# A change to a kernel

A Trainium2 kernel in raw Bass. Each change is traced through the code before it is run; then its result is given, and at the end why.

## The inputs

The reference program's inputs, by name, type and shape:

~~~text
x: float32 [12500, 128]
src: int32 [200000]
dst: int32 [200000]
edge_weight: float32 [200000]
L0_gnn_W: float32 [1, 128]
L1_gnn_W_n: float32 [4, 128, 64]
L1_gnn_a_src: float32 [4, 64]
L1_gnn_a_dst: float32 [4, 64]
L1_gnn_mlp_W1: float32 [256, 256]
L1_gnn_mlp_b1: float32 [256]
L1_gnn_mlp_W2: float32 [256, 128]
L1_gnn_mlp_b2: float32 [128]
L2_gnn_W: float32 [128, 128]
L2_gnn_b: float32 [128]
L3_gnn_We1: float32 [257, 128]
L3_gnn_be1: float32 [128]
L3_gnn_We2: float32 [128, 128]
L3_gnn_be2: float32 [128]
L3_gnn_Wu1: float32 [256, 128]
L3_gnn_bu1: float32 [128]
L3_gnn_Wu2: float32 [128, 128]
L3_gnn_bu2: float32 [128]
L3_gnn_gamma: float32 [128]
L3_gnn_beta: float32 [128]
~~~

## The kernel

This version passes the check below. Parts that the changes do not touch are left out, as marked.

~~~python
from contextlib import ExitStack
import concourse.bass as bass
from concourse import mybir
F32 = mybir.dt.float32
BF16 = mybir.dt.bfloat16
I32 = mybir.dt.int32
U8 = mybir.dt.uint8
ALU = mybir.AluOpType
ACT = mybir.ActivationFunctionType
AX = mybir.AxisListType
P = 128
N = 12500
F = 128
E = 200000
H = 4
DH = 64
NT = -(-N // P)
NP = NT * P
NLAST = N - (NT - 1) * P
NB = 16
EB = NB * P
B = -(-E // EB)
ELAST = E - (B - 1) * EB
PAD_NODE = NP - 1
RANKS = N + 4 * P + 4
TILES = -(-E // P)
GR = -(-TILES // 4)
SIZE = [min(4, TILES - 4 * g) for g in range(GR)]
QB, BASE, REL = 64, 32, 0
DRANKS = NP + 2 * P
# ... lines 31 to 42 stand in the diff
    return eng.tensor_scalar(out, iota, index, weight, ALU.is_equal, ALU.mult)
def prog(nc, a, out, stop=99, debug=False):
    kind = "ExternalOutput" if debug else "Internal"
    def dram(name, shape, dt):
        return nc.dram_tensor(name, shape, dt, kind=kind).ap()
    wcol_d = dram("wcol_d", (P, B * NB), F32)
    pen_d = dram("pen_d", (B * NB, P + 1), F32)
    rowpen_d = dram("rowpen_d", (2, B, NB), F32)
    lrrow_d = dram("lrrow_d", (B, EB), U8)
    base_d = dram("base_d", (B, NB), I32)
    rel_d = dram("rel_d", (B, NB), I32)
    qbase_d = dram("qbase_d", (B, NB // 4), I32)
    t0_d = dram("t0_d", (NP, W0), F32)
    t1_d = dram("t1_d", (NP, W1), F32)
    t2_d = dram("t2_d", (NP, F), F32)
    t3_d = dram("t3_d", (NP, F), F32)
    xp_d = dram("xp_d", (DRANKS, XR), F32)
    bd_d = dram("bd_d", (DRANKS, F), F32)
    deg_d = dram("deg_d", (NT, 3, P), BF16)
    far_d = dram("far_d", (sum(map(len, FETCHED)), P), I32)
    lrn_d = dram("lrn_d", (NT, P), BF16)
    with ExitStack() as top:
        def sb(name, shape, dt=F32, ctx=top):
            return ctx.enter_context(nc.sbuf_tensor(name, shape, dt))
        iota = sb("iota", [P, P])
        iotap = sb("iotap", [P, 1])
        ident = sb("ident", [P, P])
        ones = sb("ones", [P, P])
        eps = sb("eps", [P, 1])
        gout, dinv, dn = sb("gout", [P, NT], I32), sb("dinv", [P, NT]), sb("dn", [P, NT, 2])
        idx = sb("idx", [P, B, NB])
        lr = sb("lr", [P, B, NB], BF16)
        regs = sb("regs", [P, B * NB], I32)
        s_far = [top.enter_context(nc.semaphore(f"s_far{i}")) for i in range(DEEP)]
        first = top.enter_context(ExitStack())
        lrf = sb("lrf", [P, B, NB], F32, first)
        wn, vs = sb("wn", [P, H, DH], F32, first), sb("vs", [P, 2 * H], F32, first)
        wb = sb("wb", [P, F], F32, first)
        num = dict(grank=sb("grank", [P, NT], I32, first), gnode=sb("gnode", [P, NT], I32, first), degn=sb("degn", [P, NT], F32, first),
                   rb=sb("rb", [1, NT], I32, first))
        hi = sb("hi", [P, B, NB], F32, first)
        lo = sb("lo", [P, B, NB], F32, first)
        s_g = [top.enter_context(nc.semaphore(f"s_ring{i}")) for i in range(RING)]
        s_in = [top.enter_context(nc.semaphore(f"s_in{i}")) for i in range(3)]
        consts = dict(s_g=s_g, landed=[0] * RING, s_in=s_in, come=[0] * 3, s_far=s_far, far=[0] * DEEP, iota=iota, iotap=iotap, ident=ident, ones=ones, eps=eps,
# ... lines 88 to 120 left out
        w = {n: sb(f"w_{n}", shape, dt) for n, shape, dt in (
# ... lines 122 to 125 left out
        edge_light(nc, sb, "sum", t2_d, big, dict(consts, dn=dn, w=w, a=a), d)
# ... lines 127 to 129 left out
        edge_light(nc, sb, "mlp", t3_d, big, dict(consts, bet=w["bet"], crow=a["L3_gnn_We1"][2 * F:2 * F + 1, :]), dict(d, dst=bd_d))
        node3(nc, sb, big, gout, w, consts, a, d, out)
def prepare(nc, sb, acc, rows, wn, vs, c, a, d):
    ident, iota, iotap, ones, idx, lr, regs, lrf, hi, lo, wb = (
        c[n] for n in ("ident", "iota", "iotap", "ones", "idx", "lr", "regs", "lrf", "hi", "lo", "wb"))
# ... lines 135 to 138 left out
    with ExitStack() as ctx:
        def s(name, shape, dt=F32):
            return sb(name, shape, dt, ctx)
# ... lines 142 to 237 left out
        def _(e):
            e.wait_ge(s_src, 48)
            e.dma_start(wb[:, :], a["L0_gnn_W"][0:1, :].broadcast_to([P, F])).then_inc(s_x[0], 16)
# ... lines 241 to 255 left out
            for row, n in ((REL, "rel"), (BASE, "base"), (QB, "qbase")):
                x = d[n].rearrange("(o b) t -> o (b t)", o=1)
                e.dma_start(regs[row:row + 1, 0:x.shape[1]], x).then_inc(s_rb, 16)
            e.wait_ge(s_rb, 112)
        @block.tensor
        def _(e):
            e.wait_ge(s_made, CONST)
            e.wait_ge(s_made, SRCF)
            for q in range(QT):
                if q >= 2:
                    e.wait_ge(s_idx, q - 1)
                for j in range(4):
                    t = 4 * q + j
                    last = e.transpose(ti[q % 2][:, j, 0:B], srcf[:, t * P:(t + 1) * P], ident[0:B, 0:B])
# ... lines 270 to 275 left out
            for k in range(4 * QT):
# ... lines 277 to 287 left out
                for j in range(4):
                    t = 4 * q + j
                    last = e.transpose(tp[k % 2][:, j, 0:B], (wrow, hif, lof, rel)[m][:, t * P:(t + 1) * P], ident[0:B, 0:B])
                last.then_inc(s_tp, 1)
        @block.vector
        def _(e):
# ... lines 294 to 307 left out
            one_hot(e, ident[:, :], iota[:, :], iotap[:, 0:1])
# ... lines 309 to 329 left out
            e.tensor_tensor_scan(cum, start, zp.broadcast_to([B, EB]), 0.0, ALU.add, ALU.max)
# ... lines 331 to 339 left out
            e.tensor_tensor(rel.rearrange("b (t e) -> b t e", e=P), ct, c0.unsqueeze(2).broadcast_to([B, NB, P]), ALU.subtract)
# ... lines 341 to 352 left out
            e.tensor_tensor(ri[:, :].rearrange("b (q j) -> b q j", j=4), bq,
                            bq[:, :, 0:1].broadcast_to([B, QT, 4]), ALU.subtract)
            e.drain().then_inc(s_made, 1)
            def score(x, n):
                e.tensor_tensor(xw[:, 0:n, :], x[:, :, 0:F], wbp.unsqueeze(1).broadcast_to([P, n, F]), ALU.mult)
# ... lines 358 to 364 left out
                x, t, n = slot(k)
                e.wait_ge(s_x[k % 4], 16 * (k // 4 + 1 + (k % 4 < 2)))
                score(x, n).then_inc(s_sc, 1)
            score(tail, 1).then_inc(s_sc, 1)
            e.wait_ge(s_off, 1)
            e.tensor_copy(vs[:, :], pv[:, :])
            e.wait_ge(s_ev, 4 * QT)
            for x in (lrf, hi):
                e.memset(x[64:P, B - 1, ELAST // P:ELAST // P + 1], 200.0)
                e.memset(x[:, B - 1, ELAST // P + 1:NB], 200.0)
            e.drain()
            e.tensor_copy(lr[:, :, :], lrf[:, :, :])
            for q in range(4):
                e.wait_ge(c["s_g"][q], 16 * 16)
                score(flat[:, 16 * q:16 * q + 16, :], 16)
    for i, n in enumerate((3, 7, 3)):
        c["come"][i] += 16 * n
def dump(nc, src, dst):
    with nc.semaphore("s_dump" + dst.tensor.name) as s, nc.Block() as block:
        @block.sync
        def _(e):
            e.dma_start(dst, src).then_inc(s, 16)
            e.wait_ge(s, 16)
def load_values(nc, engine, ap, most):
    _, v = nc.values_load_multi_w_load_instructions(ap, engines=(engine,), min_val=0, max_val=most,
                                                    skip_runtime_bounds_check_because="no rank is above N")
    return v
def edge_light(nc, sb, mode, table, acc, c, d):
    mlp = mode == "mlp"
    NR, NS, ND, NW = RING, 4, 4, 2
    PE, DVE, SP = mybir.EngineType.PE, mybir.EngineType.DVE, mybir.EngineType.SP
    NQ = NB // 4
    with ExitStack() as ctx:
        def s(name, shape, dt=F32):
            return sb(f"{name}_{mode}", shape, dt, ctx)
        def ps(name, shape):
            return ctx.enter_context(nc.psum_tensor(f"{name}_{mode}", shape, F32))
        def sem(name):
            return ctx.enter_context(nc.semaphore(f"{name}_{mode}"))
        rows = s("rows", [P, NR, 4, F])
        idx, lr, regs = c["idx"], c["lr"], c["regs"]
        lanes = ([], FETCHED[1]) if mlp else FETCHED
        lane = {t: (q, k) for q, tiles in enumerate(lanes) for k, t in enumerate(tiles)}
        S = s("S", [P, NS, 4, P])
# ... lines 409 to 414 stand in the diff
            crowb = s("crowb", [P, F])
            dw = s("dw", [P, ND, 4, F])
            ST = s("ST", [P, 2, 4, P])
            pre = [ps(f"pre{i}", [P, 4, P]) for i in range(2)]
            s_base = sem("s_base")
            s_edge = [sem(f"s_edge{i}") for i in range(NW)]
            s_dw = [sem(f"s_dw{i}") for i in range(ND)]
            s_st, s_ex, s_pre, s_gelu = sem("s_st"), sem("s_ex"), sem("s_pre"), sem("s_gelu")
        else:
            we2, we2T = s("we2", [P, F]), s("we2T", [P, F])
            be2, be9, betc, buc = s("be2", [P, 1]), s("be9", [P, 9]), s("betc", [P, 1]), s("buc", [P, 1])
            bu2, be3 = s("bu2", [3, F]), s("be3", [3, F])
            v9, v9r, v9p = s("v9", [9, F]), s("v9r", [9, F]), s("v9p", [9, 3, F], BF16)
            mask, degf, deg = s("mask", [9, 6]), s("degf", [NT, P]), s("deg", [NT, 3, P], BF16)
            pw = ps("pw", [P, 4, P])
            s_w, s_dd, s_p, s_pv = sem("s_w"), sem("s_dd"), sem("s_p"), sem("s_pv")
            many = [len(tiles) for tiles in lanes]
            fcol, fidx = s("fcol", [P, sum(many)]), s("fidx", [sum(many), P], I32)
            px = ps("px", [P, P])
            s_fx = sem("s_fx")
        flist = c["flist"]
        frow = [s(f"frow{q}", [P, DEEP, F]) for q in range(2)]
        s_far, before = [c["s_in"], c["s_far"]], [list(c["come"]), list(c["far"])]
        s_g, landed = c["s_g"], list(c["landed"])
        s_init, s_S, s_mm, s_add = sem("s_init"), sem("s_S"), sem("s_mm"), sem("s_add")
        block = ctx.enter_context(nc.Block(no_gpsimd_drain=True))
        def near(g):
            return sum(4 * g + j not in lane for j in range(SIZE[g]))
        byte = table.rearrange("n f -> (n f)").bitcast(U8).rearrange("(o x) -> o x", o=1)
        def rows_of(e, engine, q, k, p, n):
            r0 = load_values(nc, engine, flist[32 * q:32 * q + 1, k * P + p:k * P + p + n], N * F * 4)
            for i in range(n):
                e.dma_start(frow[q][p + i:p + i + 1, k % DEEP, :].bitcast(U8), byte[:, bass.ds(r0[i], F * 4)]
                            ).then_inc(s_far[q][k % DEEP], 16)
        def fetch(e, engine, q):
            for k, t in enumerate(lanes[q]):
                if k >= DEEP:
                    e.wait_ge(s_mm, lanes[q][k - DEEP] // 4 + 1)
                for p in range(0, P, 16):
                    rows_of(e, engine, q, k, p, 16)
        def gathered(g):
            return s_g[g % NR], landed[g % NR] + 16 * sum(near(k) for k in range(g % NR, g + 1, NR))
        def windows(g):
            return s_dw[g % ND], 16 * sum(SIZE[k] for k in range(g % ND, g + 1, ND))
        @block.sync
        def _(e):
            if not mlp:
                a, wt = c["a"], c["w"]
                row = lambda n, k: a[n].rearrange("(o f) -> o f", o=1).broadcast_to([k, F])
# ... lines 464 to 483 left out
                listed = 16 + 16 * sum(n > 0 for n in many)
# ... lines 485 to 490 left out
            e.dma_start(crowb[:, :], c["crow"].broadcast_to([P, F])).then_inc(s_base, 16)
            e.dma_start(w[:, :, :].rearrange("p b t -> p (b t)"), d["wcol"]).then_inc(s_base, 16)
            for g in range(GR):
                b, q = divmod(g, NQ)
                if q == 0:
                    if b >= NW:
                        e.wait_ge(s_ex, (b - NW + 1) * NQ)
                    e.dma_start(lrb[:, b % NW, :], d["lrrow"][b:b + 1, :].broadcast_to([P, EB])).then_inc(s_edge[b % NW], 16)
# ... lines 499 to 504 left out
        def _(e):
            for g in range(GR):
# ... lines 507 to 516 left out
        if not mlp and many[1]:
# ... lines 518 to 521 left out
        if mlp:
            @block.scalar
            def _(e):
                for g in range(GR):
# ... lines 526 to 532 left out
        def _(e):
            e.wait_ge(s_init, 1)
            if not mlp:
                e.wait_ge(s_fx, 1)
                e.transpose(px[0:sum(many), :], fcol[:, :], c["ident"][:, :]).then_inc(s_fx, 1)
                wt = c["w"]
                e.wait_ge(s_w, 16 * 14)
                e.transpose(pw[:, 0, :], we2[:, :], c["ident"][:, :])
                e.transpose(pw[0:NT, 3, :], c["dn"][:, :, 0], c["ident"][:, :]).then_inc(s_p, 1)
                e.wait_ge(s_pv, 1)
                e.matmul(pw[:, 1, :], we2T[:, :], wt["wu"][:, 1, :], start=True, stop=True)
                e.matmul(pw[0:9, 2, :], be9[:, :], wt["wu"][:, 1, :], start=True, stop=True).then_inc(s_p, 1)
                e.wait_ge(s_pv, 2)
                e.matmul(pw[:, 0, 0:1], wt["wu"][:, 0, :], betc[:, :], start=True, stop=True).then_inc(s_p, 1)
            def expand(g):
                sw, nw = windows(g)
                e.wait_ge(sw, nw)
                if g >= 2:
                    e.wait_ge(s_pre, g - 1)
                e.wait_ge(s_st, g + 1)
                for j in range(SIZE[g]):
                    last = e.matmul(pre[g % 2][:, j, :], ST[:, g % 2, j, :], dw[:, g % ND, j, :], start=True, stop=True)
                last.then_inc(s_ex, 1)
            def place(g, r0):
                if g >= 2:
                    e.wait_ge(s_add, g - 1)
                e.matmul(pn[g % 2][:, :], zb[:, 0:P], zb[:, :], start=True, stop=False)
                e.wait_ge(s_S, g + 1)
                if mlp:
                    e.wait_ge(s_gelu, g + 1)
                else:
                    sg, ng = gathered(g)
                    e.wait_ge(sg, ng)
                for j in range(SIZE[g]):
                    x = rows[:, g % NR, j, :]
                    if not mlp and 4 * g + j in lane:
                        n, k = lane[4 * g + j]
                        e.wait_ge(s_far[n][k % DEEP], before[n][k % DEEP] + 16 * P * (k // DEEP + 1))
                        x = frow[n][:, k % DEEP, :]
                    last = e.matmul(pn[g % 2][:, bass.ds(r0[j], P)], x, S[:, g % NS, j, :],
                                    start=False, stop=(j == SIZE[g] - 1))
                last.then_inc(s_mm, 1)
            lag = 1 if mlp else 0
            if mlp:
                expand(0)
            for i in range(GR + lag):
                g = i - lag
                if mlp and i + 1 < GR:
                    expand(i + 1)
                if g < 0:
                    continue
                b, q = divmod(g, NQ)
# ... lines 585 to 590 stand in the diff
            if mlp:
                e.wait_ge(s_base, 32)
                e.tensor_copy(iop[:, 1, :], crowb[:, :])
                e.tensor_copy(iop[:, 2, :], c["bet"][:, :])
            e.memset(zb[:, :], 0.0)
            e.drain().then_inc(s_init, 1)
            if not mlp:
                for q in range(2 if many[1] else 1):
                    f0, f1 = q * many[0], q * many[0] + many[q]
                    b0 = lanes[q][0] // NB
                    e.tensor_scalar(fcol[:, f0:f1], idx[:, b0:b0 + APART * (many[q] - 1) + 1:APART, NB - 1].bitcast(I32), float(F * 4), None, ALU.mult)
                e.drain().then_inc(s_fx, 1)
                e.wait_ge(s_fx, 2)
                e.tensor_copy(fidx[:, :], px[0:sum(many), :])
                e.drain().then_inc(s_fx, 1)
                wt = c["w"]
                e.wait_ge(s_w, 16 * 14)
                e.tensor_copy(be9[:, :], be2[:, :].broadcast_to([P, 9]))
                e.wait_ge(s_p, 1)
                e.tensor_copy(we2T[:, :], pw[:, 0, :])
                e.tensor_copy(degf[:, :], pw[0:NT, 3, :])
                e.drain().then_inc(s_pv, 1)
                e.memset(wt["one3"][:, :], 1.0)
                p9 = c["iotap"][0:9, 0:1]
                e.tensor_scalar(mask[:, 0:1], p9, 3.0, None, ALU.is_lt)
                e.tensor_scalar(mask[:, 2:3], p9, 6.0, None, ALU.is_ge)
                for i in range(3):
                    e.tensor_scalar(mask[:, 3 + i:4 + i], p9, float(i), None, ALU.is_equal)
                e.drain()
                e.tensor_tensor(mask[:, 1:2], mask[:, 0:1], mask[:, 2:3], ALU.add)
                e.drain()
                e.tensor_scalar(mask[:, 1:2], mask[:, 1:2], -1.0, 1.0, ALU.mult, ALU.add)
                e.wait_ge(s_p, 2)
                e.tensor_copy(wt["V"][:, :], pw[:, 1, :])
                e.tensor_copy(v9[:, :], pw[0:9, 2, :])
                e.drain().then_inc(s_pv, 1)
                def parts(x, out, n):
                    for i in range(3):
                        e.tensor_copy(out[:, i, :], x)
                        e.drain()
                        if i < 2:
                            e.tensor_tensor(x, x, out[:, i, :], ALU.subtract)
                            e.drain()
# ... lines 634 to 662 left out
            def hot(g):
# ... lines 664 to 667 left out
                e.tensor_tensor(S[:, g % NS, 0:n, :], iop[:, 0, :].unsqueeze(1).broadcast_to([P, n, P]),
                                lr[:, b, 4 * q:4 * q + n].unsqueeze(2).broadcast_to([P, n, P]),
# ... lines 670 to 686 left out
            def add(g, r0):
# ... lines 688 to 690 left out
                e.tensor_tensor(w, w, pn[g % 2][:, :], ALU.add).then_inc(s_add, 1)
            def shift(u):
                t, n = unit(u)
                v = acc[:, 0, t * P:(t + n) * P].rearrange("p (t f) -> p t f", f=F)
                e.tensor_tensor(v, v, iop[:, 2, :].unsqueeze(1).broadcast_to([P, n, F]), ALU.add)
            lag = 2 if mlp else 1
            if mlp:
# ... lines 698 to 700 left out
            for i in range(GR + lag):
                if i + 1 < GR:
                    hot(i + 1)
                if mlp and i < GR:
                    finish(i)
                if mlp and i + 2 < GR:
                    spread(i + 2)
                if mlp and i % 15 == 8 and i // 15 < UNITS:
# ... lines 709 to 712 left out
                if g % 16 == 0:
                    most = min(16, GR - g)
# ... lines 715 to 717 left out
    for k in range(0 if mlp else len(FETCHED[0])):
# ... lines 719 to 721 left out
    for g in range(GR):
        c["landed"][g % NR] += 16 * sum(4 * g + j not in FETCHED[1] + ([] if mlp else FETCHED[0]) for j in range(SIZE[g]))
CHAIN = ("score", "scoreT", "scan1", "row1", "scanI", "col1", "scan2", "row2", "scanJ", "col2", "scan3", "exp",
         "sum1", "row3", "scanT", "col3", "sum2", "row4", "scanK", "col4", "norm", "wT", "wc")
def edge_soft(nc, sb, heads, table, acc, hist, c, d):
    gat = heads > 1
    GB, last_sizes = (8, [7]) if gat else (16, [8, 8, 8, 5, 5, 5])
    TB = 4 * GB
    sizes = [GB] * ((GR - sum(last_sizes)) // GB) + last_sizes
    NBAT = len(sizes)
    first = [sum(sizes[:b]) for b in range(NBAT)]
    batch = [b for b in range(NBAT) for _ in range(sizes[b])]
    assert len(batch) == GR
    blocks = 2 if gat else 1
    wid = H * DH if gat else F
    width = W1 if gat else W0
    NR, NS, LB = 2 * GB, 2 if gat else 4, 8
    AHEAD = NR - 2
    STEPS, ROOT = 6, 28
    count = [TB if gat else min(4 * n, TILES - 4 * f) for f, n in zip(first, sizes)]
    fetched = [min(4 * n, TILES - 4 * f) for f, n in zip(first, sizes)]
    PE, DVE, SP = mybir.EngineType.PE, mybir.EngineType.DVE, mybir.EngineType.SP
    ident, ones, idx, lr, regs = c["ident"], c["ones"], c["idx"], c["lr"] if heads > 1 else c["lrf"], c["regs"]
    with ExitStack() as ctx:
        def s(name, shape, dt=F32):
            return sb(f"{name}_h{heads}", shape, dt, ctx)
        def ps(name, shape):
            return ctx.enter_context(nc.psum_tensor(f"{name}_h{heads}", shape, F32))
        def sem(name):
            return ctx.enter_context(nc.semaphore(f"{name}_h{heads}"))
        rows = s("rows", [P, NR, 4, width]) if gat else c["rows"]
        early = 0 if gat else GX
        S = s("S", [P, NS, 4, P])
        zb = s("zb", [P, 512], BF16)
        pen = s("pen", [P, 2, P + 1])
        cap = s("cap", [P, P + 1])
        sc = s("sc", [P, TB, heads])
        f, g1, wr = s("f", [P, P]), s("g1", [P, P]), s("wr", [P, P])
        col = s("col", [P, 1])
        alpha = s("alpha", [P, blocks])
        wc = s("wc", [P, 2, TB * heads])
        al = s("al", [1, heads])
        line = s("line", [1, TB * heads])
        class Line:
            def __init__(self, n):
                k = n + 1
                self.k = k
                self.R, self.I, self.RB, self.J, self.T, self.cap = (
                    s(f"{x}{n}", [1, heads * k]) for x in ("R", "I", "RB", "J", "T", "cr"))
                self.pen = [s(f"rp{n}_{i}", [1, 2, heads, k]) for i in range(2)]
            def part(self, x, i, j):
                return x[:, :].rearrange("o (h k) -> o h k", h=heads)[:, :, i:j]
        sized = {n: Line(n) for n in sorted(set(count), reverse=True)}
        whole, lines = sized[TB], [sized[n] for n in count]
        def row_pen(b):
            return lines[b].pen[b % 2]
        pn = [ps(f"pn{i}", [P, blocks, 512]) for i in range(2)]
        iop = ps("iop", [P, P + 1])
# ... lines 780 to 785 stand in the diff
            ST = s("ST", [P, 2, 4, P], BF16)
            ex = ps("ex", [P, TB, 3, H])
            dn, dinv, gout = c["dn"], c["dinv"], c["gout"]
            s_dn, s_sq = sem("s_dn"), sem("s_sq")
            s_lrb, s_dw = [sem(f"s_lrb{i}") for i in range(2)], [sem(f"s_dw{i}") for i in range(4)]
            s_st, s_ex, s_scv = sem("s_st"), sem("s_ex"), sem("s_scv")
        else:
            ho, lo = s("ho", [P, 2, 4, NT], BF16), s("lo1", [P, 2, 4, P], BF16)
            xw = s("xw", [P, 4 * (GX - GB), F])
            s_zero = sem("s_zero")
            HEAD, NUMBER = 44, GR - sum(last_sizes)
            cnt, ne, cum, local, pos, away, node, ntri = (s(n, [NT, P]) for n in
                                                          ("cnt", "ne", "cum", "local", "pos", "away", "node", "ntri"))
            lrh, off = s("lrh", [NT, P], BF16), s("off", [NT, 2])
            nump = ps("np", [P, 512])
            s_ho, s_hm, s_num, s_off, s_lrn = (sem(n) for n in ("s_ho", "s_hm", "s_num", "s_off", "s_lrn"))
        s_gb = [sem(f"s_gb{i}") for i in range(2)]
        s_pen = [sem(f"s_pen{i}") for i in range(2)]
        s_init, s_chain, s_S, s_sca, s_mm, s_add = (sem(n) for n in ("s_init", "s_chain", "s_S", "s_sca", "s_mm", "s_add"))
        block = ctx.enter_context(nc.Block(no_gpsimd_drain=True))
        def at(b, name):
            return b * len(CHAIN) + CHAIN.index(name) + 1
        def signal(b):
            return c["s_g"][b - NBAT] if NBAT - b < len(last_sizes) else s_gb[b % 2]
        def landed(b):
            if NBAT - b < len(last_sizes):
                return signal(b), c["landed"][b - NBAT] + 16 * fetched[b]
            own = [fetched[k] if gat else max(0, fetched[k] - max(0, 4 * GX - 4 * first[k])) for k in range(b % 2, b + 1, 2)]
            return signal(b), 16 * sum(own)
        def own_tiles(g):
            return 1 if gat else 0
        def stages(i):
            b = 0 if i < 0 else batch[i] + 1 if i < GR else NBAT
            if b == NBAT:
                return []
            span = min(STEPS, sizes[b - 1] if b else STEPS)
            k = i - (first[b] - span)
            return [(b, step) for step in range(k * STEPS // span, (k + 1) * STEPS // span)] if k >= 0 else []
        def counted(i):
            return [] if gat or i < 0 else [g for g in ((2 * i, 2 * i + 1) if i < HEAD else (i + HEAD,)) if g < GR]
        @block.sync
        def _(e):
            for b in range(NBAT):
                n, have, t0 = count[b], fetched[b], 4 * first[b]
                if gat:
                    for k in range(0, have, LB):
# ... lines 832 to 835 left out
                        e.dma_start(lrb[:, m % 2, :], d["lrrow"].rearrange("(o b) e -> o (b e)", o=1)[:, m * LB * P:(m + 1) * LB * P]
                                    .broadcast_to([P, LB * P])).then_inc(s_lrb[m % 2], 16)
# ... lines 838 to 853 left out
                if gat and b == 1:
# ... lines 855 to 860 left out
        def _(e):
            for g in range(early, GR):
# ... lines 863 to 870 left out
        def _(e):
# ... lines 872 to 889 left out
            def scale(g):
# ... lines 891 to 893 left out
                for j in range(SIZE[g] - own_tiles(g)):
                    t = 4 * (g - first[b]) + j
                    for h in range(heads):
                        v = rows[:, g % NR, j, h * DH:(h + 1) * DH] if gat else rows[:, g % NR, j, 0:F]
                        last = e.activation(v, v, ACT.Copy, scale=wc[:, b % 2, t * heads + h:t * heads + h + 1])
                last.then_inc(s_sca, 1)
            for i in range(-STEPS, GR):
                if gat and i == ROOT:
                    e.wait_ge(s_dn, 16)
                    e.activation(dinv[:, :], dn[:, :, 0], ACT.Sqrt, bias=ones[:, 0:1]).then_inc(s_sq, 1)
                for b, step in stages(i):
                    if step == 0:
                        caps(b)
                    if step == 0 and b == 0 and not gat:
# ... lines 908 to 916 left out
                if 0 <= i + 1 < GR:
                    scale(i + 1)
        @block.tensor
        def _(e):
# ... lines 921 to 923 left out
            def turn(b, after, out, x):
                e.wait_ge(s_chain, at(b, after))
                n = x.shape[0]
                e.transpose(out, x, ident[0:n, 0:n]).then_inc(s_chain, 1)
            def chain_mid(b, step):
                n = count[b] * heads
                entries = lines[b].I[:, 0:n] if not gat else line[:, 0:n]
                later = lines[b].J[:, 1:n + 1] if not gat else line[:, 0:n]
                if step == 0:
                    turn(b, "score", scT[0:n, :], sc[:, :, :].rearrange("p t h -> p (t h)")[:, 0:n])
                if step == 1:
                    turn(b, "scanI", cp[0:n, :], entries)
                if step == 2:
                    turn(b, "scanJ", cp[0:n, :], later)
                if step == 3:
                    turn(b, "sum1", rp[:, 0:n], f[0:n, P - 1:P])
                if step == 4:
                    turn(b, "sum2", rp[:, 0:n], g1[0:n, 0:1])
                if step == 5:
                    turn(b, "norm", wp[:, b % 2, 0:n], wr[0:n, :])
            def chain_end(b, step):
                n = count[b] * heads
                if step == 0:
                    turn(b, "scan1", rp[:, 0:n], f[0:n, P - 1:P])
                if step == 1:
                    turn(b, "scan2", rp[:, 0:n], g1[0:n, 0:1])
                if step == 3:
                    turn(b, "scanT", cp[0:n, :], lines[b].T[:, 0:n] if not gat else line[:, 0:n])
                if step == 4:
                    e.wait_ge(s_chain, at(b, "scanK"))
                    if not gat:
                        e.matmul(ap, ones[0:1, :], al[:, :], start=True, stop=True)
                    else:
                        for k in range(2):
                            e.matmul(ap[k * DH:(k + 1) * DH, :], ones[0:1, 0:DH], al[:, k:heads:2], start=True, stop=True)
                    turn(b, "scanK", cp[0:n, :], lines[b].J[:, 1:n + 1] if not gat else line[:, 0:n])
            def expand(g):
                b = batch[g]
                if g == first[b] and b > 0:
                    e.wait_ge(s_chain, at(b - 1, "score"))
                m = 4 * g // LB
                if 4 * g % LB == 0:
                    e.wait_ge(s_dw[m % 4], 16 * sum(min(LB, TILES - k * LB) for k in range(m % 4, m + 1, 4)))
                e.wait_ge(s_st, g + 1)
                for j in range(SIZE[g]):
                    t = 4 * (g - first[b]) + j
                    last = e.matmul(ex[:, t, :, :].rearrange("p k h -> p (k h)"), ST[:, g % 2, j, :], dw[:, b % 2, t, :].bitcast(BF16),
                                    start=True, stop=True)
                last.then_inc(s_ex, 1)
            def clear(g):
                if g >= 2:
                    e.wait_ge(s_add, g - 1)
                for k in range(blocks):
                    e.matmul(pn[g % 2][:, k, :], zb[:, 0:P], zb[:, :], start=True, stop=False)
                e.wait_ge(s_S, g + 1)
                e.wait_ge(s_sca, g + 1)
                if gat:
                    e.wait_ge(s_scv, g + 1)
            def place(g, j, r0):
                last_tile = j == SIZE[g] - 1
                for k in range(blocks):
                    last = e.matmul(pn[g % 2][:, k, bass.ds(r0, P)], rows[:, g % NR, j, k * P:(k + 1) * P],
                                    S[:, g % NS, j, :], start=False, stop=last_tile)
                if last_tile:
                    last.then_inc(s_mm, 1)
            def tally(g):
                e.wait_ge(s_ho, g + 1)
                for j in range(SIZE[g]):
                    last = e.matmul(hist[:, :], ho[:, g % 2, j, :], lo[:, g % 2, j, :], start=False, stop=False)
                last.then_inc(s_hm, 1)
            def number():
                e.matmul(hist[:, :], zb[:, 0:NT], zb[:, 0:P], start=False, stop=True).then_inc(s_hm, 1)
                e.wait_ge(s_num, 1)
                last = cum[:, P - 1:P]
                e.matmul(nump[0:1, 0:NT], last, ntri[:, 0:NT], start=True, stop=True)
                e.matmul(nump[0:NT, P:P + 1], ntri[:, 0:NT], last, start=True, stop=True)
                e.matmul(nump[0:NT, P + 1:P + 2], ones[0:NT, 0:NT], last, start=True, stop=True).then_inc(s_off, 1)
                e.wait_ge(s_num, 3)
                for k, t in enumerate((cnt, pos, node)):
                    last = e.transpose(nump[:, P + 8 + k * NT:P + 8 + (k + 1) * NT], t[:, :], ident[0:NT, 0:NT])
                last.then_inc(s_off, 1)
            for i in range(-AHEAD if gat else -STEPS, GR):
                todo = stages(i)
                for g in counted(i - 1):
                    tally(g)
                if i >= 0:
                    if i % 4 == 0:
                        most = min(16, TILES - 4 * i)
                        r0 = load_values(nc, PE, regs[REL:REL + 1, 4 * i:4 * i + most], 3 * P)
                    clear(i)
                    for j in range(min(2, SIZE[i])):
                        place(i, j, r0[4 * (i % 4) + j])
                for k, (b, step) in enumerate(todo):
                    chain_mid(b, step)
                    if k < len(todo) - 1:
                        chain_end(b, step)
                if i >= 0:
                    for j in range(2, SIZE[i]):
                        place(i, j, r0[4 * (i % 4) + j])
                for b, step in todo[-1:]:
                    chain_end(b, step)
                if hist is not None and i == NUMBER:
# ... lines 1026 to 1031 stand in the diff
            e.tensor_copy(iop[:, P:P + 1], c["iotap"][:, 0:1])
            e.memset(zb[:, :], 0.0)
            if gat:
                e.memset(acc[:, :, :], 0.0)
            e.memset(whole.I[:, :], -BIG)
            e.memset(whole.T[:, :], 0.0)
            for L in sized.values():
                e.memset(L.RB[:, :], -BIG)
                for t in L.pen:
                    e.memset(t[:, :, :, :], -BIG)
            e.drain().then_inc(s_init, 1)
            def from_row(L, x, i, n):
                return e.tensor_copy(L.part(x, i, i + n), rp[:, 0:n * heads].rearrange("o (t h) -> o h t", h=heads))
            def to_line(L, x, i, n, last):
                if not gat:
                    return last
                e.drain()
                return e.tensor_copy(line[:, 0:n * heads].rearrange("o (t h) -> o h t", h=heads), L.part(x, i, i + n))
            def forward(L, out, x, bound, start, op):
                return e.tensor_tensor_scan(out[:, :], bound, x[:, :], start, ALU.min, op)
            def backward(L, b, out, x):
                return e.tensor_tensor_scan(out[:, ::-1], row_pen(b)[:, 1, :, :].rearrange("o h k -> o (h k)")[:, ::-1],
                                            x[:, ::-1], -BIG, ALU.min, ALU.max)
            def scan_back(b, out, x, start):
                n = count[b] * heads
                return e.tensor_tensor_scan(out[0:n, ::-1], pen[0:n, b % 2, P:0:-1], x[0:n, ::-1], start, ALU.min, ALU.max)
            def chain_first(b, step):
                n, L = count[b], lines[b]
                old, k0 = lines[b - 1], count[b - 1]
                m = n * heads
                if step == 0:
                    sg, ng = landed(b)
                    if ng > 0:
                        e.wait_ge(sg, ng)
                    if not gat and b == GX // GB and GX % GB:
                        e.wait_ge(c["s_g"][GX // 4], 16 * 4 * (GX % 4))
                        x = rows[:, GB:GX, :, :].rearrange("p g t f -> p (g t) f")
                        n0 = 4 * (GX - GB)
                        e.tensor_tensor(xw[:, 0:n0, :], x[:, :, 0:F], c["wb"][:, :].unsqueeze(1).broadcast_to([P, n0, F]), ALU.mult)
                        e.drain()
                        e.tensor_reduce(x[:, :, F:F + 1], xw[:, 0:n0, :], AX.X, ALU.add)
                        e.drain()
                    ng = -(-fetched[b] // 4)
                    u = first[b] % NR
                    assert not gat or u + ng <= NR
                    sw = rows[:, u:min(NR, u + ng), :, wid:wid + heads]
                    sv = sc[:, 0:4 * ng, :].rearrange("p (g t) h -> p g t h", t=4)
                    if not gat:
# ... lines 1080 to 1134 left out
            def chain_second(b, step):
# ... lines 1136 to 1157 left out
                if step == 3:
# ... lines 1159 to 1165 left out
                    if gat:
# ... lines 1167 to 1179 left out
            def hot(g):
# ... lines 1181 to 1184 left out
                e.tensor_tensor(S[:, g % NS, 0:n, :], iop[:, 0:P].unsqueeze(1).broadcast_to([P, n, P]),
                                lr[:, b16, t:t + n].unsqueeze(2).broadcast_to([P, n, P]),
                                ALU.is_equal).then_inc(s_S, 1)
            def halves(g):
# ... lines 1189 to 1192 left out
                e.tensor_tensor(ho[:, g % 2, 0:n, :], iop[:, 0:NT].unsqueeze(1).broadcast_to([P, n, NT]),
                                c["hi"][:, b16, t:t + n].unsqueeze(2).broadcast_to([P, n, NT]), ALU.is_equal)
                e.tensor_tensor(lo[:, g % 2, 0:n, :], iop[:, 0:P].unsqueeze(1).broadcast_to([P, n, P]),
                                c["lo"][:, b16, t:t + n].unsqueeze(2).broadcast_to([P, n, P]), ALU.is_equal).then_inc(s_ho, 1)
            def number():
                n = c["num"]
                e.tensor_scalar(ntri[:, :], c["iota"][0:NT, :], c["iotap"][0:NT, 0:1], None, ALU.is_gt)
                e.tensor_scalar(node[:, :], c["iotap"][0:NT, 0:1].broadcast_to([NT, P]), float(P), None, ALU.mult)
                e.wait_ge(s_hm, GR + 1)
# ... lines 1202 to 1232 left out
            def scale(g):
# ... lines 1234 to 1236 left out
                for j in range(SIZE[g] - own_tiles(g), SIZE[g]):
                    t = 4 * (g - first[b]) + j
                    v = rows[:, g % NR, j, 0:H * DH].rearrange("p (h d) -> p h d", h=H)
                    w = wp[:, b % 2, t * heads:(t + 1) * heads].unsqueeze(2).broadcast_to([P, H, DH])
                    last = e.tensor_tensor(v, v, w, ALU.mult)
                last.then_inc(s_scv, 1)
            def spread(g):
# ... lines 1244 to 1250 left out
                e.tensor_tensor(ST[:, g % 2, 0:n, :].rearrange("p t e -> p (t e)"), lrb[:, m % 2, k:k + n * P],
                                iop[:, P:P + 1].broadcast_to([P, n * P]), ALU.is_equal).then_inc(s_st, 1)
            def add(g, r0):
                e.drain()
                e.wait_ge(s_mm, g + 1)
                if g == 0 and not gat:
                    e.wait_ge(s_zero, 1)
                if g == first[batch[g]]:
                    v = acc[:, :, bass.ds(r0, 1)]
                    e.tensor_tensor(v, v, alpha[:, :].unsqueeze(2), ALU.mult)
                    e.drain()
                w = acc[:, :, bass.ds(r0, 4 * P)]
                e.tensor_tensor(w, w, pn[g % 2][:, :, :], ALU.add).then_inc(s_add, 1)
            if gat:
                spread(0)
            for i in range(-AHEAD if gat else -STEPS, GR + 1):
                todo = stages(i)
                if i >= 1:
                    g = i - 1
                    if g % 16 == 0:
                        r0 = load_values(nc, DVE, regs[QB:QB + 1, g:min(g + 16, GR)], N)
# ... lines 1272 to 1277 left out
                if gat and 0 <= i + 1 < GR:
# ... lines 1279 to 1281 left out
                if not gat and 0 <= i + 1 < GR:
# ... lines 1283 to 1287 left out
                if gat and i == ROOT + 4:
# ... lines 1289 to 1291 left out
                if gat and 0 <= i + 1 < GR:
                    scale(i + 1)
                if gat and 0 <= i + 1 + AHEAD < GR:
# ... lines 1295 to 1310 left out
def node0(nc, sb, acc, wn, vs, c, a, d):
    ACTE = mybir.EngineType.Activation
    ident = c["ident"]
    with ExitStack() as ctx:
        def s(name, shape, dt=F32):
            return sb(f"n0_{name}", shape, dt, ctx)
        def ps(name, shape):
            return ctx.enter_context(nc.psum_tensor(f"n0_{name}", shape, F32))
# ... lines 1319 to 1332 left out
        pa, pe, pt = ps("pa", U4), ps("pe", U4), ps("pt", U4)
        ph = ps("ph", [P, 4, 512])
# ... lines 1335 to 1343 left out
        def load_lr(e, u):
            t, n = unit(u)
            e.dma_start(lr[u % 3][:, 0:n * P], d["lrn"].rearrange("(o t) p -> o (t p)", o=1)[:, t * P:(t + n) * P]
                        .broadcast_to([P, n * P])).then_inc(s_in[u % 3], 16)
# ... lines 1348 to 1368 left out
        def _(e):
# ... lines 1370 to 1375 left out
            for i in range(NX):
                e.wait_ge(s_sc[i], 16 * sum(unit(u)[1] for u in range(i, UNITS, NX)))
        @block.tensor
        def _(e):
            def turn_acc(u):
# ... lines 1381 to 1384 left out
                for j in range(n):
                    last = e.transpose(pa[:, j, :], win[u % 2][:, j, :], ident[:, :])
# ... lines 1387 to 1396 left out
            def turn(u):
# ... lines 1398 to 1401 left out
                for j in range(n):
                    last = e.transpose(pt[:, j, :], xs[u % NX][:, j, 0:F], ident[:, :])
# ... lines 1404 to 1424 left out
        def _(e):
# ... lines 1426 to 1438 left out
            def normal(u):
                n = unit(u)[1]
                e.wait_ge(s_rs, u + 1)
                if u >= NX:
                    e.wait_ge(s_sc[u % NX], 16 * sum(unit(k)[1] for k in range(u % NX, u, NX)))
# ... lines 1444 to 1472 left out
        def _(e):
# ... lines 1474 to 1499 left out
            def scores(u):
# ... lines 1501 to 1505 left out
                e.tensor_copy(o[:, 0:n, W1 - 1:W1], grank[:, t:t + n].unsqueeze(2))
                xo = xs[u % NX]
                e.tensor_copy(xo[:, 0:n, F + 6:F + 7], degn[:, t:t + n].unsqueeze(2))
                e.tensor_copy(xo[:, 0:n, F + 7:F + 8], gnode[:, t:t + n].unsqueeze(2))
# ... lines 1510 to 1531 left out
def node1(nc, sb, big, dn, dinv, gout, c, a, d):
    ident = c["ident"]
    with ExitStack() as ctx:
        def s(name, shape, dt=F32):
            return sb(f"n1_{name}", shape, dt, ctx)
        def ps(name, shape):
            return ctx.enter_context(nc.psum_tensor(f"n1_{name}", shape, F32))
# ... lines 1539 to 1549 left out
        ph = [ps(f"ph{i}", [P, 2, 4 * P]) for i in range(2)]
        po = [ps(f"po{i}", U4) for i in range(2)]
        pt = [ps(f"pt{i}", U4) for i in range(2)]
# ... lines 1553 to 1563 left out
        def _(e):
# ... lines 1565 to 1568 left out
            e.dma_start(b2[:, :], a["L1_gnn_mlp_b2"].rearrange("(o f) -> o f", o=1).broadcast_to([P, F])).then_inc(s_w2, 16)
# ... lines 1570 to 1585 left out
        def _(e):
# ... lines 1587 to 1609 left out
            def turn(u):
# ... lines 1611 to 1614 left out
                for j in range(n):
                    last = e.transpose(pt[u % 2][:, j, :], t2[u % 2][:, j, :], ident[:, :])
# ... lines 1617 to 1669 left out
        def _(e):
            e.wait_ge(s_w2, 32)
            def settle(u):
# ... lines 1673 to 1677 left out
                e.tensor_tensor(y[u % 2][:, 0:n, :], x, b2[:, :].unsqueeze(1).broadcast_to([P, n, F]), ALU.add)
# ... lines 1679 to 1688 left out
            def weigh(u):
# ... lines 1690 to 1694 left out
                e.tensor_tensor(t2[u % 2][:, 0:n, :], big[:, 0, t * P:(t + n) * P].rearrange("p (t f) -> p t f", f=F),
                                dinv[:, t:t + n].unsqueeze(2).broadcast_to([P, n, F]), ALU.mult).then_inc(s_t2, 1)
# ... lines 1697 to 1706 left out
CHUNKS = [range(sum(SIZES3[:k]), sum(SIZES3[:k + 1])) for k in range(len(SIZES3))]
# ... lines 1708 to 1713 left out
def node2(nc, sb, big, dinv, w, c, a, d):
    ident = c["ident"]
    with ExitStack() as ctx:
        def s(name, shape, dt=F32):
            return sb(f"n2_{name}", shape, dt, ctx)
        def ps(name, shape):
            return ctx.enter_context(nc.psum_tensor(f"n2_{name}", shape, F32))
# ... lines 1721 to 1727 left out
        pa, pt = [ps(f"pa{i}", U4) for i in range(2)], [ps(f"pt{i}", U4) for i in range(2)]
        pg = [ps(f"pg{i}", [P, 4, 2, F]) for i in range(2)]
# ... lines 1730 to 1785 left out
        def _(e):
# ... lines 1787 to 1793 left out
            def turn(u):
# ... lines 1795 to 1798 left out
                for j in range(n):
                    last = e.transpose(pt[u % 2][:, j, :], big[:, 0, (t + j) * P:(t + j + 1) * P], ident[:, :])
# ... lines 1801 to 1854 left out
        def _(e):
# ... lines 1856 to 1869 left out
            def fill(u):
# ... lines 1871 to 1874 left out
                e.tensor_tensor(tb[u % 2][:, 0:n, :], pg[u % 2][:, 0:n, 1, :], w["be"][:, :].unsqueeze(1).broadcast_to([P, n, F]),
# ... lines 1876 to 1883 left out
def node3(nc, sb, big, gout, w, c, a, d, out):
    ident = c["ident"]
    with ExitStack() as ctx:
        def s(name, shape, dt=F32):
            return sb(f"n3_{name}", shape, dt, ctx)
        def ps(name, shape):
            return ctx.enter_context(nc.psum_tensor(f"n3_{name}", shape, F32))
# ... lines 1891 to 1899 left out
        pt, pu, po = ([ps(f"{x}{i}", [P, 4 * P]) for i in range(2)] for x in ("pt", "pu", "po"))
# ... lines 1901 to 1905 left out
        def sent(upto):
            i = upto % 12 // 3
            return s_o[i], 16 * sum(unit(k)[1] for k in range(upto + 1) if k % 12 // 3 == i)
# ... lines 1909 to 1911 left out
        def slot(k, second):
            base = sum(count(m) + count(m - 1) for m in range(k))
# ... lines 1914 to 1933 left out
        def _(e):
# ... lines 1935 to 1941 left out
            for i in range(4):
                e.wait_ge(s_o[i], 16 * sum(unit(u)[1] for u in range(UNITS) if u % 12 // 3 == i))
        @block.tensor
        def _(e):
            def turn(u):
# ... lines 1947 to 1949 left out
                for j in range(n):
                    last = e.transpose(pt[u % 2][:, j * P:(j + 1) * P], big[:, 0, (t + j) * P:(t + j + 1) * P], ident[:, :])
# ... lines 1952 to 2027 left out
        def _(e):
# ... lines 2029 to 2041 left out
            def second(u):
# ... lines 2043 to 2049 left out
                e.tensor_tensor(v1, v1, w["gam"][:, :].unsqueeze(1).broadcast_to(bc), ALU.mult)
# ... lines 2051 to 2098 left out
def kernel(**inputs):
# ... lines 2100 to 2104 left out
    for name in _INS:
        v = np.ascontiguousarray(inputs[name])
        arrays[f"in_{name}"] = v
        a[name] = nc.dram_tensor(f"in_{name}", v.shape, mybir.dt.from_np(v.dtype), kind="ExternalInput").ap()
    wt = np.ascontiguousarray(np.transpose(np.asarray(inputs["L1_gnn_W_n"]), (2, 0, 1)))
    arrays["in_WnT"] = wt
    a["WnT"] = nc.dram_tensor("in_WnT", wt.shape, F32, kind="ExternalInput").ap()
# ... lines 2112 to 2114 left out
    a["aT"] = nc.dram_tensor("in_aT", at.shape, F32, kind="ExternalInput").ap()
# ... lines 2116 to 2119 left out
~~~

## The check

Each version is built for the chip and then run in the instruction-level simulator with its race detector on. The run must end, and the outputs must be finite and agree with the reference within bounds. A version can fail by a data race, a semaphore race, a deadlock, NaN or inf, wrong values, a read of memory that it has not written, or a refusal by the build. The simulator fills memory that was never written with NaN and refuses most reads of bytes that still belong to an earlier tile. The race detector takes semaphore waits and drains, with what follows from them, as order. Queue order serves between TensorE's matmuls and transposes, except in the row-tile case below; on another engine it does not order a compute instruction's write after an earlier compute instruction's read, whatever the distance. It also counts as data races, when nothing orders them, two engines on one PSUM bank and 32-partition quadrant, reads included; two matmuls from different row tiles of one tiling mode into one bank and quadrant; and two Pool instructions in which different Q7 cores both read or both write the same 16 partitions, the cores being counted from each operand's start partition. A wait on an engine's compute instruction covers its earlier compute instructions. Most reads of SBUF or PSUM bytes last written under another tensor's name are refused, padding included.

## Change 1, to the kernel above

~~~diff
--- before.py
+++ after.py
@@ -31,12 +31,17 @@
 BIG = 1.0e30
 SEED = 1597463007.0
 RING = 8
+AWAKE = {"soft": 3, "gat": 4, "sum": 4, "mlp": 2}
 APART = 6
 FETCHED = ([NB * b + NB - 1 for b in range(3, 96, APART)], [NB * b + NB - 1 for b in range(6, 96, APART)])
 DEEP = 3
 W0, W1, XR = F + 1, H * DH + H + 1, F + 8
 GX = 18
 assert B <= P and ELAST % P == 64
+def stay_awake(e, spare, ident, n):
+    for _ in range(n):
+        w = spare.shape[1]
+        e.matmul(spare, ident[:, :], ident[:, :].unsqueeze(1).broadcast_to([P, w // P, P]), start=True, stop=True)
 def one_hot(eng, out, iota, index, weight=None):
     if weight is None:
         return eng.tensor_scalar(out, iota, index, None, ALU.is_equal)
@@ -409,6 +414,7 @@
         zb = s("zb", [P, 512], BF16)
         iop = ps("iop", [P, 3, P])
         pn = [ps(f"pn{i}", [P, 512]) for i in range(2)]
+        spare = ps("spare", [P, 512])
         if mlp:
             lrb = s("lrb", [P, NW, EB], U8)
             w = s("w", [P, B, NB])
@@ -585,6 +591,8 @@
                 if q == 0:
                     r0 = load_values(nc, PE, regs[REL:REL + 1, b * NB:(b + 1) * NB], 3 * P)
                 place(g, r0[4 * q:4 * q + 4])
+                if g < GR - 2:
+                    stay_awake(e, spare[:, :], c["ident"], AWAKE["mlp" if mlp else "sum"])
         @block.vector
         def _(e):
             e.tensor_copy(iop[:, 0, :], c["iota"][:, :])
@@ -780,6 +788,7 @@
         small = ps("small", [P, 512])
         scT, rp, cp, ap = small[:, 0:P], small[0:1, P:2 * P], small[:, 2 * P:2 * P + 1], small[:, 2 * P + 8:2 * P + 8 + blocks]
         wp = ps("wp", [P, 2, TB * heads])
+        spare = small[:, 3 * P:4 * P] if gat else ps("spare", [P, 512])[:, :]
         if gat:
             lrb = s("lrb", [P, 2, LB * P], U8)
             dw = s("dw", [P, 2, TB, 3 * H // 2])
@@ -1026,6 +1035,8 @@
                     number()
                 if gat and i + AHEAD < GR:
                     expand(i + AHEAD)
+                if i < GR - 2:
+                    stay_awake(e, spare, ident, AWAKE["gat" if gat else "soft"])
         @block.vector
         def _(e):
             e.tensor_copy(iop[:, 0:P], c["iota"][:, :])
~~~

### Trace

1. Hunks in order.
   - Hunk 1: adds the constant `AWAKE` and the helper `stay_awake`. The helper issues n matmuls into `spare`, with `ident` stationary and `ident` broadcast as moving operand, `start=True, stop=True`, with no wait and no increment.
   - Hunk 2: `edge_light` gets PSUM tensor `spare` [P,512], 2 KiB per partition.
   - Hunk 3: the TensorE loop of `edge_light` calls it after `place`, for g < GR - 2, 4 or 2 matmuls.
   - Hunk 4: `edge_soft` sets `spare` to `small[:, 3P:4P]` when `gat`, else to a new [P,512] tensor.
   - Hunk 5: the TensorE loop of `edge_soft` calls it at the end of each trip with i < GR - 2, 4 or 3 matmuls.

2. Operands of `stay_awake`. `ident` is a float32 SBUF tensor, filled by `one_hot(e, ident[:, :], ...)` in `prepare`, and the old transposes already read it. The output is float32 PSUM, 512 or 128 columns, at most one bank. The moving operand is [P, w // P, P] with a zero step: [P,4,128] or [P,1,128], matching the output in element count. Its rank differs from the 2-D output; the printed lines do not show whether the builder minds, so a small doubt remains.

3. PSUM room. `edge_light` sum: `iop` 1, `pn` 2, `pw` 1, `px` 1, `spare` 1, six banks at one each. In mlp: `iop` 1, `pn` 2, `pre` 2, `spare` 1, also six. Soft: `pn` 2 x 1, `iop` 1, `small` 1, `wp` 1, `nump` 1, `spare` 1 make seven; `hist` [NT,P] makes eight. Gat: `pn` 2 x 2, `iop` 1, `small` 1, `wp` 1, `ex` 1, already eight. This explains why gat has no tensor of its own. The printed allocations fit; allocations among the omitted outer lines cannot be counted.

4. `edge_light` calls. Here `spare` is a separate 2 KiB tensor that no other engine reads or writes. GR: TILES = 1563, GR = 391, so g = 0 to 388 call it. Writes repeat on one engine, the full array each time, so queue order serves. Does `start=True` harm the open group in `pn`? That group lies in another bank, and it has closed at `stop=(j == SIZE[g] - 1)`. No fault shows in mlp or sum.

5. Soft calls. `spare` is again separate, and `small` is left alone. The open accumulation in `hist`, kept over many trips with `start=False`, would lose its bits only if `spare` shared its bank. A 2 KiB tensor filling one bank does not share one. This closes for soft.

6. Gat calls. `small` is [P,512] float32, 2048 bytes: one bank. `rp` is `small[0:1, P:2 * P]`, `scT` and `cp` are other columns, and `spare` is columns 384 to 511 on all 128 partitions. The columns are disjoint, but the bank is the same and all four quadrants overlap. The Trainium skill's PSUM page says a TensorE write and a VectorE read of one bank and quadrant collide even at disjoint columns. Is any VectorE read of `small` left unordered with the new matmuls?

7. First trip with a chain. Batch 0 has span 6, so `stages(-6)` is [(0, 0)]. TensorE runs `chain_mid(0, 0)`, then `chain_end(0, 0)`: `turn(b, "scan1", rp[:, 0:n], ...)` waits `s_chain` >= 3 and increments it to 4 ("row1"). VectorE's helper `from_row` copies `rp[:, 0:n * heads]`; the lines calling it are left out, but "scanI", step 5 of the chain, must consume "row1". TensorE waits for 5 only in the next trip: `turn(b, "scanI", cp[0:n, :], entries)` at i = -5.

8. Between them TensorE executes `expand(8)` and then four `stay_awake` matmuls. Could `expand(8)` order the read? Its waits: `s_chain` >= at(0,"score") = 1, already met; `s_dw[0]`, raised by DMA; and `s_st` >= 9. `spread(8)` supplies the ninth increment. VectorE begins with `spread(0)`, and the guard `0 <= i + 1 + AHEAD < GR`, AHEAD = 14, fits `spread(i + 15)`, so spread 8 falls in its trip i = -7, before the "row1" read of trip -5. None of these follows that read.

9. So the four matmuls write quadrant 0 of the `small` bank while VectorE may be reading `rp` there. The queue does not help across engines. The same pattern recurs in later trips: at i = -5 and each later chain stage, the `turn` ending the trip publishes a result in `small` and `stay_awake` follows at once. The old code was safe because each next write to `small` first waited on `s_chain`.

10. Other effects in gat. `start=True` clears the bank's written-bits, but `scT`, `rp`, `cp` and `ap` are written by transposes or by matmuls with `start=True, stop=True`, which accumulate nothing. Values would survive; no deadlock arises, since no semaphore is touched.

11. Weighing. The rank of the moving operand and the unseen PSUM allocations are minor build doubts. The missing order between `stay_awake` and VectorE's reads of `small` holds on every schedule in the gat pass. The forecast is a data race as a PSUM bank conflict.

Verdict before the run: it fails with a data race (chance of passing: 5 in 100).

### Result

The version failed with a data race.

~~~text
PsumBankConflict: PSUM bank conflict (core 0): PE WRITE(small_h4) and the earlier DVE READ(small_h4) both use PSUM bank 5, partitions 0-31, and nothing orders them: the earlier instruction is DVE instruction #3145 and engine PE is only synchronized with DVE instructions through #3142.
Prior Instruction I-89503 : DVE TensorCopy out=[dt.float32@R32_h4_set+1:[[132, 1], [33, 4], [1, 32]]] in=[dt.float32@small_h4_set+128:[[512, 1], [1, 4], [4, 32]]] 
Current Instruction I-60281 :  PE Matmult out=[dt.float32@small_h4_set+384:[[512, 128], [1, 128]]] in=[dt.float32@ident_set:[[128, 128], [1, 128]], dt.float32@ident_set:[[128, 128], [1, 128]]] start_tensor_calc=True stop_tensor_calc=True tile_size=(128, 128) tile_position=(0, 0) 
~~~

## Trying a fix

Steps 7 to 9 found it: DVE #3145 is a copy out of `small_h4` columns from 128 (`rp`), PE knows DVE only through #3142, and the matmul writes columns from 384. PSUM is full, so gat needs a bank whose last reader TensorE has awaited: the next group's `pn`.

~~~diff
--- before.py
+++ after.py
@@ -789,5 +789,5 @@
         scT, rp, cp, ap = small[:, 0:P], small[0:1, P:2 * P], small[:, 2 * P:2 * P + 1], small[:, 2 * P + 8:2 * P + 8 + blocks]
         wp = ps("wp", [P, 2, TB * heads])
-        spare = small[:, 3 * P:4 * P] if gat else ps("spare", [P, 512])[:, :]
+        spare = None if gat else ps("spare", [P, 512])[:, :]
         if gat:
             lrb = s("lrb", [P, 2, LB * P], U8)
@@ -1037,5 +1037,7 @@
                     expand(i + AHEAD)
                 if i < GR - 2:
-                    stay_awake(e, spare, ident, AWAKE["gat" if gat else "soft"])
+                    if gat and i >= 1:
+                        e.wait_ge(s_add, i)
+                    stay_awake(e, pn[(i + 1) % 2][:, 0, 0:P] if gat else spare, ident, AWAKE["gat" if gat else "soft"])
         @block.vector
         def _(e):
~~~

Waiting for `s_add` >= i covers `add(i - 1)`, the last read of `pn[(i + 1) % 2]`. `clear(i + 1)` makes the same wait next, so no deadlock is added, and its `start=True` matmuls overwrite the spare values. No PSUM is added. The soft pass already ran before the message; a fault in the later sum or mlp pass could still have been hidden, but their spare bank is separate. Chance of passing: 92 in 100.

The patched version passed the check.

The run confirms that the gat matmuls in `pn` build and draw no race; the patched version was not run on a chip. The patch cures the fault, with no order that `clear(i + 1)` did not already take. From i = 1 on, the gat matmuls now come after the `s_add` wait instead of before it; in the trips up to i = 0 they have no wait. That "The soft pass already ran before the message" rests on left-out call lines, so it is only likely.

## Why change 1 failed

The rule is the check's, and the Trainium skill's PSUM page states it too: two engines on one bank and 32-partition quadrant collide, disjoint columns included. By that page such a read mostly returns wrong data and the run ends with status 1004, so a run on a chip could go wrong where the two overlap in time (not run). Before the change, the `s_chain` waits in front of the writes to `small` protected these reads.

The trace in hindsight. Steps 6 to 8 decided it: one bank, a published `rp`, and an `expand(8)` whose waits do not follow the read. Recounting gives the same chain values 3, 4 and 5, `s_st` 9 and AHEAD 14.

Step 9 is false in "each later chain stage, the `turn` ending the trip publishes a result in `small`": at step 5 of the chain the only turn writes `wp`, another tensor and bank. Its wait for "norm" most likely follows the read of the "col4" result; where `ap` is read stands in left-out lines.

Step 8 inferred `spread(8)` in trip -7, and step 7 the "row1" read, from left-out lines; the message supports the read. The patched version settles the doubts of steps 2 and 3: the broadcast operand builds, and the soft and `edge_light` spare tensors fit. The trace named no second fault, and the run of the patched version showed none.

To carry over. When matmuls are aimed at unused columns of a live PSUM tensor, check by bank and quadrant whether another engine may be reading or writing its other columns at that time, and which wait orders that access and the matmul.
